# A change to a kernel

A Trainium2 kernel in Tile. Each change is traced through the code before it is run; then its result is given, and at the end why.

## The inputs

The reference program's inputs, by name, type and shape:

~~~text
x: float32 [8, 512, 256]
ctx_1024: float32 [8, 512, 256]
mask_1x1xSxS2_ik0: int32 [1, 1, 512, 512]
g_xattn: float32 [1]
g_ffn: float32 [1]
L0_xattn_wq: float32 [256, 256]
L0_xattn_bq: float32 [256]
L0_xattn_wk: float32 [256, 256]
L0_xattn_bk: float32 [256]
L0_xattn_wv: float32 [256, 256]
L0_xattn_bv: float32 [256]
L0_xattn_wo: float32 [256, 256]
L0_xattn_bo: float32 [256]
L0_ffn_router_w: float32 [256, 8]
L0_ffn_router_b: float32 [8]
L0_ffn_expert_up: float32 [8, 1024, 256]
L0_ffn_expert_down: float32 [8, 256, 1024]
~~~

## The kernel

This version passes the check below.

~~~python
from collections import deque
from contextlib import ExitStack
import concourse.bass as bass
import concourse.tile as tile
from concourse import mybir
from concourse.masks import make_identity
from concourse._compat import with_exitstack
F32 = mybir.dt.float32
I32 = mybir.dt.int32
U32 = mybir.dt.uint32
AF = mybir.ActivationFunctionType
ALU = mybir.AluOpType
AX = mybir.AxisListType
PSUM = bass.MemoryType.PSUM
P = 128
B, S, D = 8, 512, 256
H, DH = 16, 16
E, FF = 8, 1024
DC = D // P
QT = S // P
FC = FF // P
EPS = 1e-5
NEG = -1e9
RSQRT_MAGIC = 1597463007.0
@with_exitstack
def flamingo_layer(ctx: ExitStack, tc: tile.TileContext, a: dict, out: bass.AP):
    nc = tc.nc
    const = ctx.enter_context(tc.tile_pool(name="const", bufs=1))
    keep = ctx.enter_context(tc.tile_pool(name="keep", bufs=1))
    wpool = ctx.enter_context(tc.tile_pool(name="experts", bufs=2))
    def fixed(shape, name, dtype=F32):
        return const.tile(shape, dtype, tag=name, name=name)
    xs = [keep.tile([P, QT, D], F32, tag=f"x{b}", name=f"x{b}") for b in range(B)]
    x2T = [keep.tile([P, DC, S], F32, tag=f"x2T{b}", name=f"x2T{b}") for b in range(B)]
    comb = [keep.tile([P, QT, E], F32, tag=f"comb{b}", name=f"comb{b}") for b in range(B)]
    def token_rows(ap, b):
        return ap[b * S : (b + 1) * S, :].rearrange("(t p) d -> p t d", p=P)
    def load_x(b):
        nc.sync.dma_start(out=xs[b], in_=token_rows(a["x"], b))
    experts = {}
    def load_expert(e):
        up = wpool.tile([P, DC, FF], F32, tag="up", name=f"up{e}")
        down = wpool.tile([P, FC, D], F32, tag="down", name=f"down{e}")
        nc.sync.dma_start(out=up, in_=a["upT"][e].rearrange("(c p) f -> p c f", p=P))
        nc.sync.dma_start(out=down, in_=a["downT"][e].rearrange("(c p) d -> p c d", p=P))
        experts[e] = (up, down)
    load_x(0)
    w = {}
    for n in ("wqT", "wkT", "wvT", "woT"):
        w[n] = fixed([P, DC, D], n)
    bq = fixed([P, DC], "bq")
    bk = fixed([P, DC], "bk")
    bv = fixed([P, D], "bv")
    bo = fixed([P, D], "bo")
    rw = fixed([P, DC, E], "rw")
    rb = fixed([P, E], "rb")
    gates = fixed([P, 2], "gates")
    tg = fixed([P, 2], "tg")
    def load_w(n):
        nc.sync.dma_start(out=w[n], in_=a[n].rearrange("(c p) d -> p c d", p=P))
    nc.gpsimd.dma_start(out=bq, in_=a["bq"])
    nc.gpsimd.dma_start(out=bk, in_=a["bk"])
    nc.gpsimd.dma_start(out=bv, in_=a["bv"].partition_broadcast(P))
    nc.gpsimd.dma_start(out=bo, in_=a["bo"].partition_broadcast(P))
    nc.gpsimd.dma_start(out=rb, in_=a["rb"].partition_broadcast(P))
    nc.gpsimd.dma_start(out=gates[:, 0:1], in_=a["g_xattn"].partition_broadcast(P))
    nc.gpsimd.dma_start(out=gates[:, 1:2], in_=a["g_ffn"].partition_broadcast(P))
    nc.gpsimd.dma_start(out=rw, in_=a["rw"].rearrange("(c p) e -> p c e", p=P))
    ident = fixed([P, P], "ident")
    make_identity(nc, ident)
    ones = fixed([P, P], "ones")
    nc.gpsimd.memset(ones, 1.0)
    iota_i = fixed([P, E], "iota_i", I32)
    nc.gpsimd.iota(iota_i, pattern=[[1, E]], base=0, channel_multiplier=0)
    iota = fixed([P, E], "iota")
    nc.vector.tensor_copy(iota, iota_i)
    nc.scalar.activation(tg, gates, AF.Tanh)
    half = fixed([P, 2], "half")
    ident_v = ident.rearrange("p (g r i) -> p g r i", r=2, i=DH)
    for r in range(2):
        nc.vector.tensor_reduce(half[:, r : r + 1], ident_v[:, :, r, :], AX.XY, ALU.add)
    nc.vector.tensor_scalar(half, half, 1.0 / DH**0.5, None, ALU.mult)
    negm = fixed([P, QT, S], "negm")
    qscale = fixed([P, 2, S], "qscale")
    with ExitStack() as att:
        pool = lambda name, bufs, **kw: att.enter_context(tc.tile_pool(name=name, bufs=bufs, **kw))
        p2 = pool("att2", 2)
        p4 = pool("att4", 3)
        small = pool("small", 4)
        ps_s = pool("ps_s", 3, space=PSUM)
        ps_g = pool("ps_g", 3, space=PSUM)
        ps_av = pool("ps_av", 2, space=PSUM)
        def bank(name):
            return ps_g.tile([P, 512], F32, tag="g", name=name)
        ctxs = {}
        def load_ctx(b):
            t = p2.tile([P, DC, S], F32, tag="ctxT", name=f"ctxT{b}")
            nc.sync.dma_start(out=t, in_=a["ctxT"][b].rearrange("(c p) s -> p c s", p=P))
            ctxs[b] = t
        load_w("wkT")
        load_ctx(0)
        load_w("wqT")
        mask_i = p2.tile([P, QT, S], I32, tag="q", name="mask_i")
        nc.sync.dma_start(out=mask_i, in_=a["mask"].rearrange("(t p) k -> p t k", p=P))
        load_w("wvT")
        load_w("woT")
        nc.vector.tensor_scalar(negm, mask_i, 0.0, NEG, ALU.is_equal, ALU.mult)
        some = fixed([P, QT], "some")
        nc.vector.tensor_reduce(some, negm, AX.X, ALU.max)
        nc.vector.tensor_scalar(some, some, NEG / 2, None, ALU.is_gt)
        some_ps = bank("some_ps")
        for t in range(QT):
            diag = small.tile([P, P], F32, tag="diag", name=f"diag{t}")
            nc.vector.tensor_scalar(diag, ident, some[:, t : t + 1], None, ALU.mult)
            nc.tensor.matmul(some_ps[:, t * P : (t + 1) * P], lhsT=ones, rhs=diag, start=True, stop=True)
        for r in range(2):
            nc.vector.tensor_scalar(qscale[:, r, :], some_ps, half[:, r : r + 1], None, ALU.mult)
        def layernorm_scale(b, which):
            nm = f"{which}_{b}"
            mv = small.tile([P, QT, 2], F32, tag="mv", name=f"mv_{nm}")
            for t in range(QT):
                st = small.tile([P, 6], F32, tag="st", name=f"st_{nm}_{t}")
                nc.vector.bn_stats(st, xs[b][:, t, :])
                nc.vector.bn_aggr(mv[:, t, :], st)
            v = small.tile([P, QT], F32, tag="var", name=f"var_{nm}")
            nc.vector.tensor_scalar(v, mv[:, :, 1], EPS, None, ALU.add)
            y = small.tile([P, QT], F32, tag="rstd", name=f"rstd_{nm}")
            nc.vector.tensor_scalar(y.bitcast(I32), v.bitcast(I32), -0.5, RSQRT_MAGIC, ALU.mult, ALU.add)
            for i in range(3):
                yy = small.tile([P, QT], F32, tag="yy", name=f"yy_{nm}_{i}")
                nc.vector.tensor_tensor(yy, y, y, ALU.mult)
                hv = small.tile([P, QT], F32, tag="hv", name=f"hv_{nm}_{i}")
                nc.vector.scalar_tensor_tensor(hv, yy, -0.5, v, ALU.mult, ALU.mult)
                y2 = small.tile([P, QT], F32, tag="rstd", name=f"rstd_{nm}_{i}")
                nc.vector.scalar_tensor_tensor(y2, hv, 1.5, y, ALU.add, ALU.mult)
                y = y2
            return mv, y
        def normalized_T(b, which, dst):
            said = {}
            def stats():
                said["mv"], said["rstd"] = layernorm_scale(b, which)
                said["xn"] = p2.tile([P, QT, D], F32, tag="xn", name=f"xn_{which}_{b}")
            def scale(t):
                nc.vector.tensor_scalar(
                    said["xn"][:, t, :], xs[b][:, t, :],
                    said["mv"][:, t, 0:1], said["rstd"][:, t : t + 1], ALU.subtract, ALU.mult,
                )
            def turn(c):
                ps = bank(f"xnT_ps_{which}_{b}_{c}")
                for t in range(QT):
                    nc.tensor.transpose(ps[:, t * P : (t + 1) * P], said["xn"][:, t, c * P : (c + 1) * P], ident)
                nc.scalar.copy(dst[:, c, :], ps)
            return (
                [stats]
                + [lambda t=t: scale(t) for t in range(QT)]
                + [lambda c=c: turn(c) for c in range(DC)]
            )
        qkv = {}
        def prepare(b):
            xnT = p2.tile([P, DC, S], F32, tag="xnT", name=f"xnT{b}")
            kT = p2.tile([P, DC, S], F32, tag="kT", name=f"kT{b}")
            q = p2.tile([P, 2, DC, S], F32, tag="q", name=f"q{b}")
            v = p2.tile([P, QT, D], F32, tag="v", name=f"v{b}")
            qkv[b] = (q, kT, v)
            ctxT = ctxs[b]
            def project(wt, src, c, name):
                ps = bank(f"{name}_ps_{b}_{c}")
                for dc in range(DC):
                    nc.tensor.matmul(
                        ps, lhsT=w[wt][:, dc, c * P : (c + 1) * P], rhs=src[:, dc, :],
                        start=(dc == 0), stop=(dc == DC - 1),
                    )
                return ps
            def keys(c):
                ps = project("wkT", ctxT, c, "k")
                nc.scalar.activation(kT[:, c, :], ps, AF.Identity, bias=bk[:, c : c + 1])
            def queries(c):
                ps = project("wqT", xnT, c, "q")
                for r in range(2):
                    nc.vector.scalar_tensor_tensor(
                        q[:, r, c, :], ps, bq[:, c : c + 1], qscale[:, r, :], ALU.add, ALU.mult
                    )
            def values(t):
                ps = bank(f"v_ps_{b}_{t}")
                for dc in range(DC):
                    nc.tensor.matmul(
                        ps[:, :D], lhsT=ctxT[:, dc, t * P : (t + 1) * P], rhs=w["wvT"][:, dc, :],
                        start=(dc == 0), stop=(dc == DC - 1),
                    )
                nc.vector.tensor_tensor(v[:, t, :], ps[:, :D], bv, ALU.add)
            return (
                [lambda c=c: keys(c) for c in range(DC)]
                + normalized_T(b, "a", xnT)
                + [lambda c=c: queries(c) for c in range(DC)]
                + [lambda t=t: values(t) for t in range(QT)]
            )
        def over_e(ap):
            return ap.unsqueeze(2).to_broadcast([P, QT, E])
        def over_t(ap):
            return ap.unsqueeze(1).to_broadcast([P, QT, E])
        def finish(b):
            def route():
                def t3(name, dtype=F32):
                    return small.tile([P, QT, E], dtype, tag=name, name=f"{name}{b}", bufs=2)
                def t2(name):
                    return small.tile([P, QT], F32, tag=name, name=f"{name}{b}", bufs=2)
                ps = bank(f"route_ps{b}")
                for t in range(QT):
                    for dc in range(DC):
                        nc.tensor.matmul(
                            ps[:, t * E : (t + 1) * E], lhsT=x2T[b][:, dc, t * P : (t + 1) * P], rhs=rw[:, dc, :],
                            start=(dc == 0), stop=(dc == DC - 1),
                        )
                lg = t3("lg")
                nc.vector.tensor_tensor(
                    lg, ps[:, : QT * E].rearrange("p (t e) -> p t e", e=E), over_t(rb), ALU.add
                )
                mx = t2("mx")
                nc.vector.tensor_reduce(mx, lg, AX.X, ALU.max)
                nc.vector.tensor_tensor(lg, lg, over_e(mx), ALU.subtract)
                pr = t3("pr")
                nc.scalar.activation(pr, lg, AF.Exp)
                sm = t2("sm")
                nc.vector.tensor_reduce(sm, pr, AX.X, ALU.add)
                rs = t2("rs")
                nc.vector.reciprocal(rs, sm)
                nc.vector.tensor_tensor(pr, pr, over_e(rs), ALU.mult)
                top = t3("top")
                idx = t3("idx", U32)
                for t in range(QT):
                    nc.vector.max(top[:, t, :], pr[:, t, :])
                    nc.vector.max_index(idx[:, t, :], top[:, t, :], pr[:, t, :])
                ix = t3("ix")
                nc.vector.tensor_copy(ix, idx)
                parts = []
                for i in range(2):
                    c = t3(f"pick{i}")
                    nc.vector.tensor_tensor(c, over_t(iota), over_e(ix[:, :, i]), ALU.is_equal)
                    nc.vector.tensor_tensor(c, c, over_e(top[:, :, i]), ALU.mult)
                    parts.append(c)
                nc.vector.tensor_tensor(comb[b], parts[0], parts[1], ALU.add)
                nc.vector.tensor_scalar(comb[b], comb[b], tg[:, 1:2], None, ALU.mult)
            return normalized_T(b, "f", x2T[b]) + [route]
        def scores(b, t, h, rowsum):
            q, kT, _ = qkv[b]
            c, j, r = h // 8, (h % 8) // 2, h % 2
            lo = 32 * j
            ps = ps_s.tile([P, S], F32, tag="s", name=f"s_{b}_{t}_{h}")
            nc.tensor.matmul(
                ps, lhsT=q[lo : lo + 32, r, c, t * P : (t + 1) * P], rhs=kT[lo : lo + 32, c, :],
                start=True, stop=True,
            )
            pe = p4.tile([P, S], F32, tag="pe", name=f"pe_{b}_{t}_{h}", bufs=5)
            nmax = small.tile([P, 1], F32, tag="nmax", name=f"nmax_{b}_{t}_{h}", bufs=6)
            nc.vector.tensor_tensor_reduce(
                pe, ps, negm[:, t, :], scale=-1.0, scalar=3.0e38, op0=ALU.add, op1=ALU.min, accum_out=nmax
            )
            nc.scalar.activation(pe, pe, AF.Exp, bias=nmax, scale=-1.0, accum_out=rowsum[:, h : h + 1])
            return pe
        def weigh(b, t, h, pe, av, on_scalar):
            _, _, v = qkv[b]
            ps = bank(f"pT_ps_{b}_{t}_{h}")
            for k in range(QT):
                nc.tensor.transpose(ps[:, k * P : (k + 1) * P], pe[:, k * P : (k + 1) * P], ident)
            pT = p4.tile([P, S], F32, tag="pT", name=f"pT_{b}_{t}_{h}")
            if on_scalar:
                nc.scalar.copy(pT, ps)
            else:
                nc.vector.tensor_copy(pT, ps)
            for k in range(QT):
                nc.tensor.matmul(
                    av[:, h * DH : (h + 1) * DH], lhsT=pT[:, k * P : (k + 1) * P],
                    rhs=v[:, k, h * DH : (h + 1) * DH], start=(k == 0), stop=(k == QT - 1),
                )
        def project_out(b, t, av, rowsum):
            said = {}
            def norm():
                rinv = small.tile([P, H], F32, tag="rinv", name=f"rinv_{b}_{t}")
                nc.vector.reciprocal(rinv, rowsum)
                o = p2.tile([P, H, DH], F32, tag="o", name=f"o_{b}_{t}")
                nc.vector.tensor_tensor(
                    o, av.rearrange("p (h d) -> p h d", d=DH), rinv.unsqueeze(2).to_broadcast([P, H, DH]), ALU.mult
                )
                said["o"] = o.rearrange("p h d -> p (h d)")
            def turn():
                ps = bank(f"oT_ps_{b}_{t}")
                for c in range(DC):
                    nc.tensor.transpose(ps[:, c * P : (c + 1) * P], said["o"][:, c * P : (c + 1) * P], ident)
                oT = p2.tile([P, DC, P], F32, tag="oT", name=f"oT_{b}_{t}")
                nc.scalar.copy(oT.rearrange("p c q -> p (c q)"), ps[:, :D])
                said["oT"] = oT
            def add():
                ps = bank(f"proj_ps_{b}_{t}")
                for c in range(DC):
                    nc.tensor.matmul(
                        ps[:, :D], lhsT=said["oT"][:, c, :], rhs=w["woT"][:, c, :],
                        start=(c == 0), stop=(c == DC - 1),
                    )
                y = p2.tile([P, D], F32, tag="y", name=f"y_{b}_{t}")
                nc.vector.tensor_tensor(y, ps[:, :D], bo, ALU.add)
                nc.vector.scalar_tensor_tensor(
                    xs[b][:, t, :], y, tg[:, 0:1], xs[b][:, t, :], ALU.mult, ALU.add
                )
            return [norm, turn, add]
        ORDER = [8 * c + 2 * j + r for c in range(2) for r in range(2) for j in range(4)]
        BEHIND = 2
        waiting = deque()
        steps = deque()
        def second_stage():
            args, last = waiting.popleft()
            weigh(*args)
            if last is not None:
                soon.extend(project_out(*last))
        soon = deque()
        for step in prepare(0):
            step()
        n = 0
        for b in range(B):
            if b + 1 < B:
                load_x(b + 1)
                load_ctx(b + 1)
            if b == 1:
                load_expert(0)
                load_expert(1)
            later = deque(prepare(b + 1)) if b + 1 < B else deque()
            for t in range(QT):
                rowsum = small.tile([P, H], F32, tag="rowsum", name=f"rowsum_{b}_{t}")
                av = ps_av.tile([P, D], F32, tag="av", name=f"av_{b}_{t}")
                for i, h in enumerate(ORDER):
                    pe = scores(b, t, h, rowsum)
                    last = (b, t, av, rowsum) if i == H - 1 else None
                    waiting.append(((b, t, h, pe, av, n % 2 == 0), last))
                    n += 1
                    if len(waiting) > BEHIND:
                        second_stage()
                    if soon:
                        soon.popleft()()
                        if not soon and t == 0 and b > 0:
                            steps.extend(finish(b - 1))
                    elif steps and n % 2:
                        steps.popleft()()
                    elif later and t > 0 and n % 2:
                        later.popleft()()
            while steps:
                steps.popleft()()
            while later:
                later.popleft()()
        while waiting:
            second_stage()
        while soon:
            soon.popleft()()
        for step in finish(B - 1):
            step()
    with tc.tile_pool(name="hT", bufs=2) as hpool, tc.tile_pool(
        name="ps_h", bufs=4, space=PSUM
    ) as ps_h, tc.tile_pool(name="ps_o", bufs=4, space=PSUM) as ps_o:
        def go_up(e, b):
            up = experts[e][0]
            hT = hpool.tile([P, FC, S], F32, tag="hT", name=f"hT_{e}_{b}")
            for f in range(FC):
                ps = ps_h.tile([P, S], F32, tag="h", name=f"h_ps_{e}_{b}_{f}")
                for dc in range(DC):
                    nc.tensor.matmul(
                        ps, lhsT=up[:, dc, f * P : (f + 1) * P], rhs=x2T[b][:, dc, :],
                        start=(dc == 0), stop=(dc == DC - 1),
                    )
                nc.scalar.activation(hT[:, f, :], ps, AF.Gelu)
            return hT
        def go_down(e, b, hT):
            down = experts[e][1]
            for t in range(QT):
                ps = ps_o.tile([P, D], F32, tag="o", name=f"o_ps_{e}_{b}_{t}")
                for f in range(FC):
                    nc.tensor.matmul(
                        ps, lhsT=hT[:, f, t * P : (t + 1) * P], rhs=down[:, f, :],
                        start=(f == 0), stop=(f == FC - 1),
                    )
                nc.vector.scalar_tensor_tensor(
                    xs[b][:, t, :], ps, comb[b][:, t, e : e + 1], xs[b][:, t, :], ALU.mult, ALU.add
                )
            if e == E - 1:
                nc.sync.dma_start(out=token_rows(out, b), in_=xs[b])
        behind = None
        for e in range(E):
            for b in range(B):
                hT = go_up(e, b)
                if behind is not None:
                    go_down(*behind)
                    if b == 0 and 0 < e < E - 1:
                        load_expert(e + 1)
                behind = (e, b, hT)
        go_down(*behind)
def kernel(**inputs):
    import numpy as np
    import concourse.bacc as bacc
    from concourse.bass_utils import run_bass_kernel_spmd
    def flat(name, *shape):
        return np.ascontiguousarray(inputs[name]).reshape(*shape)
    def turned(name, *axes):
        return np.ascontiguousarray(np.asarray(inputs[name]).transpose(*axes))
    given = {
        "x": flat("x", B * S, D),
        "ctxT": turned("ctx_1024", 0, 2, 1),
        "mask": flat("mask_1x1xSxS2_ik0", S, S),
        "g_xattn": flat("g_xattn", 1),
        "g_ffn": flat("g_ffn", 1),
        "wqT": turned("L0_xattn_wq", 1, 0),
        "wkT": turned("L0_xattn_wk", 1, 0),
        "wvT": turned("L0_xattn_wv", 1, 0),
        "woT": turned("L0_xattn_wo", 1, 0),
        "bq": np.ascontiguousarray(flat("L0_xattn_bq", DC, P).T),
        "bk": np.ascontiguousarray(flat("L0_xattn_bk", DC, P).T),
        "bv": flat("L0_xattn_bv", D),
        "bo": flat("L0_xattn_bo", D),
        "rw": flat("L0_ffn_router_w", D, E),
        "rb": flat("L0_ffn_router_b", E),
        "upT": turned("L0_ffn_expert_up", 0, 2, 1),
        "downT": turned("L0_ffn_expert_down", 0, 2, 1),
    }
    nc = bacc.Bacc("TRN2", target_bir_lowering=False, num_devices=1)
    arrays, args = {}, {}
    for name, v in given.items():
        arrays[f"in_{name}"] = v
        args[name] = nc.dram_tensor(f"in_{name}", v.shape, mybir.dt.from_np(v.dtype), kind="ExternalInput").ap()
    out = nc.dram_tensor("out_0", (B * S, D), F32, kind="ExternalOutput").ap()
    with tile.TileContext(nc) as tc:
        flamingo_layer(tc, args, out)
    r = run_bass_kernel_spmd(nc, [arrays], core_ids=[0])
    return r.results[0]["out_0"].reshape(B, S, D)
~~~

## The check

Each version is built for the chip and then run in the instruction-level simulator with its race detector on. The run must end, and the outputs must be finite and agree with the reference within bounds. A version can fail by a data race, a semaphore race, a deadlock, NaN or inf, wrong values, a read of memory that it has not written, or a refusal by the build. The simulator fills memory that was never written with NaN and refuses most reads of bytes that still belong to an earlier tile. Tile gives a tile its slot at its first write; tiles of one tag take their slots in the order in which the code first writes them, while other ready work may be reordered; a deadlock over slots is found when the kernel is built. The race detector takes semaphore waits and drains, with what follows from them, as order. Queue order serves between TensorE's matmuls and transposes, except in the row-tile case below; on another engine it does not order a compute instruction's write after an earlier compute instruction's read, whatever the distance. It also counts as data races, when nothing orders them, two engines on one PSUM bank and 32-partition quadrant, reads included; two matmuls from different row tiles of one tiling mode into one bank and quadrant; and two Pool instructions in which different Q7 cores both read or both write the same 16 partitions, the cores being counted from each operand's start partition. A wait on an engine's compute instruction covers its earlier compute instructions. Most reads of SBUF or PSUM bytes last written under another tensor's name are refused, padding included.

## Change 1, to the kernel above

~~~diff
--- before.py
+++ after.py
@@ -27,7 +27,7 @@
     nc = tc.nc
     const = ctx.enter_context(tc.tile_pool(name="const", bufs=1))
     keep = ctx.enter_context(tc.tile_pool(name="keep", bufs=1))
-    wpool = ctx.enter_context(tc.tile_pool(name="experts", bufs=2))
+    first = ctx.enter_context(tc.tile_pool(name="expert0", bufs=1))
     def fixed(shape, name, dtype=F32):
         return const.tile(shape, dtype, tag=name, name=name)
     xs = [keep.tile([P, QT, D], F32, tag=f"x{b}", name=f"x{b}") for b in range(B)]
@@ -38,9 +38,9 @@
     def load_x(b):
         nc.sync.dma_start(out=xs[b], in_=token_rows(a["x"], b))
     experts = {}
-    def load_expert(e):
-        up = wpool.tile([P, DC, FF], F32, tag="up", name=f"up{e}")
-        down = wpool.tile([P, FC, D], F32, tag="down", name=f"down{e}")
+    def load_expert(e, pool):
+        up = pool.tile([P, DC, FF], F32, tag="up", name=f"up{e}")
+        down = pool.tile([P, FC, D], F32, tag="down", name=f"down{e}")
         nc.sync.dma_start(out=up, in_=a["upT"][e].rearrange("(c p) f -> p c f", p=P))
         nc.sync.dma_start(out=down, in_=a["downT"][e].rearrange("(c p) d -> p c d", p=P))
         experts[e] = (up, down)
@@ -87,6 +87,7 @@
         p2 = pool("att2", 2)
         p4 = pool("att4", 3)
         small = pool("small", 4)
+        vpool = pool("values", 1)
         ps_s = pool("ps_s", 3, space=PSUM)
         ps_g = pool("ps_g", 3, space=PSUM)
         ps_av = pool("ps_av", 2, space=PSUM)
@@ -97,6 +98,9 @@
             t = p2.tile([P, DC, S], F32, tag="ctxT", name=f"ctxT{b}")
             nc.sync.dma_start(out=t, in_=a["ctxT"][b].rearrange("(c p) s -> p c s", p=P))
             ctxs[b] = t
+        vals = [vpool.tile([P, QT, H, 2 * DH], F32, tag=f"v{i}", name=f"v{i}") for i in range(2)]
+        for t in vals:
+            nc.gpsimd.memset(t[:, :, :, DH:], 1.0)
         load_w("wkT")
         load_ctx(0)
         load_w("wqT")
@@ -139,7 +143,7 @@
             said = {}
             def stats():
                 said["mv"], said["rstd"] = layernorm_scale(b, which)
-                said["xn"] = p2.tile([P, QT, D], F32, tag="xn", name=f"xn_{which}_{b}")
+                said["xn"] = p2.tile([P, QT, D], F32, tag="xn", name=f"xn_{which}_{b}", bufs=1)
             def scale(t):
                 nc.vector.tensor_scalar(
                     said["xn"][:, t, :], xs[b][:, t, :],
@@ -157,10 +161,10 @@
             )
         qkv = {}
         def prepare(b):
-            xnT = p2.tile([P, DC, S], F32, tag="xnT", name=f"xnT{b}")
+            xnT = p2.tile([P, DC, S], F32, tag="xnT", name=f"xnT{b}", bufs=1)
             kT = p2.tile([P, DC, S], F32, tag="kT", name=f"kT{b}")
             q = p2.tile([P, 2, DC, S], F32, tag="q", name=f"q{b}")
-            v = p2.tile([P, QT, D], F32, tag="v", name=f"v{b}")
+            v = vals[b % 2]
             qkv[b] = (q, kT, v)
             ctxT = ctxs[b]
             def project(wt, src, c, name):
@@ -187,7 +191,10 @@
                         ps[:, :D], lhsT=ctxT[:, dc, t * P : (t + 1) * P], rhs=w["wvT"][:, dc, :],
                         start=(dc == 0), stop=(dc == DC - 1),
                     )
-                nc.vector.tensor_tensor(v[:, t, :], ps[:, :D], bv, ALU.add)
+                nc.vector.tensor_tensor(
+                    v[:, t, :, :DH], ps[:, :D].rearrange("p (h d) -> p h d", d=DH),
+                    bv.rearrange("p (h d) -> p h d", d=DH), ALU.add,
+                )
             return (
                 [lambda c=c: keys(c) for c in range(DC)]
                 + normalized_T(b, "a", xnT)
@@ -241,51 +248,61 @@
                 nc.vector.tensor_tensor(comb[b], parts[0], parts[1], ALU.add)
                 nc.vector.tensor_scalar(comb[b], comb[b], tg[:, 1:2], None, ALU.mult)
             return normalized_T(b, "f", x2T[b]) + [route]
-        def scores(b, t, h, rowsum):
+        def scores(b, h, t):
             q, kT, _ = qkv[b]
             c, j, r = h // 8, (h % 8) // 2, h % 2
             lo = 32 * j
-            ps = ps_s.tile([P, S], F32, tag="s", name=f"s_{b}_{t}_{h}")
+            ps = ps_s.tile([P, S], F32, tag="s", name=f"s_{b}_{h}_{t}")
             nc.tensor.matmul(
                 ps, lhsT=q[lo : lo + 32, r, c, t * P : (t + 1) * P], rhs=kT[lo : lo + 32, c, :],
                 start=True, stop=True,
             )
-            pe = p4.tile([P, S], F32, tag="pe", name=f"pe_{b}_{t}_{h}", bufs=5)
-            nmax = small.tile([P, 1], F32, tag="nmax", name=f"nmax_{b}_{t}_{h}", bufs=6)
+            pe = p4.tile([P, S], F32, tag="pe", name=f"pe_{b}_{h}_{t}", bufs=5)
+            nmax = small.tile([P, 1], F32, tag="nmax", name=f"nmax_{b}_{h}_{t}", bufs=6)
             nc.vector.tensor_tensor_reduce(
                 pe, ps, negm[:, t, :], scale=-1.0, scalar=3.0e38, op0=ALU.add, op1=ALU.min, accum_out=nmax
             )
-            nc.scalar.activation(pe, pe, AF.Exp, bias=nmax, scale=-1.0, accum_out=rowsum[:, h : h + 1])
+            nc.scalar.activation(pe, pe, AF.Exp, bias=nmax, scale=-1.0)
             return pe
-        def weigh(b, t, h, pe, av, on_scalar):
-            _, _, v = qkv[b]
-            ps = bank(f"pT_ps_{b}_{t}_{h}")
+        def turn_weights(b, h, t, pe, pT, on_vector):
+            ps = bank(f"pT_ps_{b}_{h}_{t}")
             for k in range(QT):
                 nc.tensor.transpose(ps[:, k * P : (k + 1) * P], pe[:, k * P : (k + 1) * P], ident)
-            pT = p4.tile([P, S], F32, tag="pT", name=f"pT_{b}_{t}_{h}")
-            if on_scalar:
-                nc.scalar.copy(pT, ps)
+            src = ps.rearrange("p (k q) -> p k q", q=P)
+            dst = pT[:, :, t * P : (t + 1) * P]
+            if on_vector:
+                nc.vector.tensor_copy(dst, src)
             else:
-                nc.vector.tensor_copy(pT, ps)
-            for k in range(QT):
-                nc.tensor.matmul(
-                    av[:, h * DH : (h + 1) * DH], lhsT=pT[:, k * P : (k + 1) * P],
-                    rhs=v[:, k, h * DH : (h + 1) * DH], start=(k == 0), stop=(k == QT - 1),
-                )
-        def project_out(b, t, av, rowsum):
+                nc.scalar.copy(dst, src)
+        def weigh(b, h, k, pT, av):
+            lo = 32 * ((h % 8) // 2)
+            nc.tensor.matmul(
+                av[lo : lo + 32, :], lhsT=qkv[b][2][:, k, h, :], rhs=pT[:, k, :], start=(k == 0), stop=(k == QT - 1)
+            )
+        def divide(b, c, r, av, o):
             said = {}
-            def norm():
-                rinv = small.tile([P, H], F32, tag="rinv", name=f"rinv_{b}_{t}")
-                nc.vector.reciprocal(rinv, rowsum)
-                o = p2.tile([P, H, DH], F32, tag="o", name=f"o_{b}_{t}")
+            def fetch():
+                said["raw"] = p2.tile([P, S], F32, tag="raw", name=f"raw_{b}_{c}_{r}")
+                nc.scalar.copy(said["raw"], av)
+            def turn():
+                ps = bank(f"o_ps_{b}_{c}_{r}")
+                for t in range(QT):
+                    nc.tensor.transpose(ps[:, t * P : (t + 1) * P], said["raw"][:, t * P : (t + 1) * P], ident)
+                parts = ps.rearrange("p (t j i) -> p t j i", t=QT, i=2 * DH)
+                rinv = small.tile([P, QT, 4], F32, tag="rinv", name=f"rinv_{b}_{c}_{r}")
+                nc.vector.reciprocal(rinv, parts[:, :, :, DH])
                 nc.vector.tensor_tensor(
-                    o, av.rearrange("p (h d) -> p h d", d=DH), rinv.unsqueeze(2).to_broadcast([P, H, DH]), ALU.mult
-                )
-                said["o"] = o.rearrange("p h d -> p (h d)")
+                    o.rearrange("p t (c j r) d -> p t c j r d", c=2, r=2)[:, :, c, :, r, :],
+                    parts[:, :, :, :DH], rinv.unsqueeze(3).to_broadcast([P, QT, 4, DH]), ALU.mult,
+                )
+            return [fetch, turn]
+        def project_out(b, t, o):
+            said = {}
             def turn():
+                row = o[:, t].rearrange("p h d -> p (h d)")
                 ps = bank(f"oT_ps_{b}_{t}")
                 for c in range(DC):
-                    nc.tensor.transpose(ps[:, c * P : (c + 1) * P], said["o"][:, c * P : (c + 1) * P], ident)
+                    nc.tensor.transpose(ps[:, c * P : (c + 1) * P], row[:, c * P : (c + 1) * P], ident)
                 oT = p2.tile([P, DC, P], F32, tag="oT", name=f"oT_{b}_{t}")
                 nc.scalar.copy(oT.rearrange("p c q -> p (c q)"), ps[:, :D])
                 said["oT"] = oT
@@ -301,17 +318,25 @@
                 nc.vector.scalar_tensor_tensor(
                     xs[b][:, t, :], y, tg[:, 0:1], xs[b][:, t, :], ALU.mult, ALU.add
                 )
-            return [norm, turn, add]
-        ORDER = [8 * c + 2 * j + r for c in range(2) for r in range(2) for j in range(4)]
+            return [turn, add]
         BEHIND = 2
-        waiting = deque()
-        steps = deque()
-        def second_stage():
-            args, last = waiting.popleft()
-            weigh(*args)
-            if last is not None:
-                soon.extend(project_out(*last))
-        soon = deque()
+        GROUPS = [(c, r) for c in range(2) for r in range(2)]
+        scored, weighing = deque(), deque()
+        soon, steps = deque(), deque()
+        def second_stage(n):
+            b, h, t, pe, pT, av, o = scored.popleft()
+            turn_weights(b, h, t, pe, pT, n % 3 == 0)
+            if t == QT - 1:
+                weighing.extend((b, h, k, pT, av, o) for k in range(QT))
+        def third_stage():
+            b, h, k, pT, av, o = weighing.popleft()
+            weigh(b, h, k, pT, av)
+            if k == QT - 1 and h % 8 >= 6:
+                soon.extend(divide(b, h // 8, h % 2, av, o))
+                if (h // 8, h % 2) == GROUPS[-1]:
+                    for t in range(QT):
+                        soon.extend(project_out(b, t, o))
+                    soon.extend(finish(b))
         for step in prepare(0):
             step()
         n = 0
@@ -319,39 +344,36 @@
             if b + 1 < B:
                 load_x(b + 1)
                 load_ctx(b + 1)
+                steps.extend(prepare(b + 1))
             if b == 1:
-                load_expert(0)
-                load_expert(1)
-            later = deque(prepare(b + 1)) if b + 1 < B else deque()
-            for t in range(QT):
-                rowsum = small.tile([P, H], F32, tag="rowsum", name=f"rowsum_{b}_{t}")
-                av = ps_av.tile([P, D], F32, tag="av", name=f"av_{b}_{t}")
-                for i, h in enumerate(ORDER):
-                    pe = scores(b, t, h, rowsum)
-                    last = (b, t, av, rowsum) if i == H - 1 else None
-                    waiting.append(((b, t, h, pe, av, n % 2 == 0), last))
-                    n += 1
-                    if len(waiting) > BEHIND:
-                        second_stage()
-                    if soon:
-                        soon.popleft()()
-                        if not soon and t == 0 and b > 0:
-                            steps.extend(finish(b - 1))
-                    elif steps and n % 2:
-                        steps.popleft()()
-                    elif later and t > 0 and n % 2:
-                        later.popleft()()
+                load_expert(0, first)
+            o = p2.tile([P, QT, H, DH], F32, tag="o", name=f"o{b}", bufs=1)
+            for c, r in GROUPS:
+                av = ps_av.tile([P, S], F32, tag="av", name=f"av_{b}_{c}_{r}")
+                for j in range(4):
+                    h = 8 * c + 2 * j + r
+                    pT = p2.tile([P, QT, S], F32, tag="pT", name=f"pT_{b}_{h}")
+                    for t in range(QT):
+                        scored.append((b, h, t, scores(b, h, t), pT, av, o))
+                        if weighing:
+                            third_stage()
+                        if len(scored) > BEHIND:
+                            second_stage(n)
+                        n += 1
+                        if soon:
+                            soon.popleft()()
+                        elif steps:
+                            steps.popleft()()
             while steps:
                 steps.popleft()()
-            while later:
-                later.popleft()()
-        while waiting:
-            second_stage()
+        while scored:
+            second_stage(n)
+            n += 1
+        while weighing:
+            third_stage()
         while soon:
             soon.popleft()()
-        for step in finish(B - 1):
-            step()
-    with tc.tile_pool(name="hT", bufs=2) as hpool, tc.tile_pool(
+    with tc.tile_pool(name="expert", bufs=2) as rest, tc.tile_pool(name="hT", bufs=2) as hpool, tc.tile_pool(
         name="ps_h", bufs=4, space=PSUM
     ) as ps_h, tc.tile_pool(name="ps_o", bufs=4, space=PSUM) as ps_o:
         def go_up(e, b):
@@ -382,12 +404,12 @@
                 nc.sync.dma_start(out=token_rows(out, b), in_=xs[b])
         behind = None
         for e in range(E):
+            if e + 1 < E:
+                load_expert(e + 1, rest)
             for b in range(B):
                 hT = go_up(e, b)
                 if behind is not None:
                     go_down(*behind)
-                    if b == 0 and 0 < e < E - 1:
-                        load_expert(e + 1)
                 behind = (e, b, hT)
         go_down(*behind)
 def kernel(**inputs):
~~~

### Trace

1. The diff, in order.
 - `wpool` (bufs=2) becomes `first`, pool "expert0", bufs=1; `load_expert` takes a pool.
 - Pool `values` with fixed tiles `v0`, `v1` [P,4,16,32], whose upper 16 columns per head are set to 1.0 on Pool.
 - Tag `xn` gets bufs=1; tag `xnT` gets bufs=1; `v = vals[b % 2]`.
 - `values` writes `v[:, t, :, :DH]`.
 - `scores` loses `rowsum`; `weigh` splits into `turn_weights` (writes pT per head, [P,4,512]) and a transposed `weigh` into `av[lo:lo+32, :]`.
 - `divide` (tags `raw`, `rinv`, `o`) replaces `norm`; `project_out` keeps two steps.
 - The loop becomes heads outer, t inner, with queues `scored`, `weighing`, `soon`, `steps`; `finish(b)` now goes onto `soon`, `prepare(b+1)` onto `steps`.
 - Pool `expert` (bufs=2) in the second phase; `load_expert(e + 1, rest)` comes before each expert's loop.

2. Space in bytes per partition, attention phase. const: 8192 weights, 8192 negm, 4096 qscale, 2048 bv/bo, 1024 ident/ones, 352 small ones = 23904. keep: 32768 + 32768 + 1024 = 66560. expert0: 16384. att2: ctxT 8192, q 16384, xn 4096, xnT 4096, kT 8192, raw 4096, o 4096, pT 16384, oT 2048, y 2048 = 69632. pe 10240. values 16384. small: diag 2048, six tags of 128 = 768, nmax 192, rinv 256, seven route tags 1792, three more 192 = 5248. The sum is 208352. The Trainium skill's SBUF page gives about 208 KiB usable, 212992. The old version summed the same way gives 208608, so this one is smaller by 256. The second phase is 106848 + 32768 + 32768. PSUM stays 3 + 3 + 2 = 8 banks. Space closes.

3. Does `weigh` break accumulation? lhsT is [128,32], rhs [128,512], output 32 partitions at 32j, one full bank. Four heads of a group use j = 0..3, so four quadrants. The skill's PSUM page clears `has_written` per bank and written quadrant, and M=32 covers just one. All contract over 128 partitions, so there is one row tile. `start` at k=0 to `stop` at k=3 runs whole for each head. This closes.

4. Are the ones written and the v rows in range? `memset(t[:, :, :, DH:], 1.0)` writes 16..31; `values` writes 0..15 for all t before any `weigh` of that b in code. Transposed, row 32j+16 of `av` holds the row sum, and `parts[:, :, :, DH]` reads it per head j. In `o`, head 8c+2j+r matches `(c j r)`. `reciprocal` and `tensor_tensor` each take one PSUM input. Values close.

5. Suspicion: does a single `xn` slot survive the interleaving of `prepare` and `finish`? Both use `normalized_T`, whose steps are stats, scale 0..3, turn 0..1. First count the queues. An iteration i (64 per b) pushes item i, runs `third_stage` if `weighing`, then `second_stage` if more than 2 are scored. So item i is turned at iteration i+2. A head's t=3 item, 4m+3, is turned at 4m+5, and its four weighs run at 4m+6..4m+9.

6. b=0: `steps` holds `prepare(1)`, 2 + 1 + 4 + 2 + 2 + 4 = 15 entries. `soon` first gets something when group 0 ends: item 15 turned at 17, weighs at 18..21, divide appended at 21. The steps ran at iterations 0..14 without interruption. So `xn_a_1` is written and fully read before anything else. Group 1 ends at 37, group 2 at 53; each adds two entries, popped in two iterations. `soon` is empty from 55.

7. b=1: `steps.extend(prepare(2))`. The last head of b=0 has item 63, turned at global iteration 65, b=1's iteration 1. Its weighs run at 66..69, iterations 2..5. Iterations 0..4 find `soon` empty and pop: keys 0, keys 1, stats, scale 0, scale 1 of `prepare(2)`. So `xn_a_2` has been first written, by `said["xn"][:, 0, :]`, and holds the only `xn` slot.

8. Iteration 5: `third_stage` runs first, k == 3, h = 15, so (1,1) is `GROUPS[-1]`. `soon` receives divide (2), project_out (8), `finish(0)` (8). `if soon:` goes before `elif steps:`. Iterations 5 and 6 divide, 7..14 project, 15 is stats of "f" for b=0, 16 is scale 0, which first writes `xn_f_0`. Iterations 17..19 are scales 1..3; 20 and 21 turns into `xnT_ps_f_0_0` and `_1`; 22 route. At 21 group 0 of b=1 adds its divide, run at 23 and 24. Only from 25 on do scale 2, scale 3 and the turns of `prepare(2)` come.

9. Can `xn_f_0` get a slot? The slot belongs to `xn_a_2` until all its accessors finish, among them turn 0 and turn 1 of `prepare(2)`, coded at about iterations 27 and 28. A reorder of ready work could in principle bring those forward. Test it: they write `bank("xnT_ps_a_2_c")`, tag "g". Tiles of tag "g" are first written in code order, and `xnT_ps_f_0_0` is coded earlier, at iteration 20. That bank is first written by a transpose reading `xn_f_0`.
 The ring is: scale 0 of `xn_f_0` waits for `xn_a_2`'s release; the release waits for the turn into `xnT_ps_a_2_0`; that bank's first write waits for the first write of `xnT_ps_f_0_0`; that transpose waits for scale 0 of `xn_f_0`. No outside event breaks it. With two `xn` slots as before, `xn_f_0` would have had its own.

10. Does some other line drain `steps` before? `while steps: steps.popleft()()` runs only after all 64 iterations of a b. At the end of b=0 `steps` was already empty. The order is fixed by Python, so the ring is in every schedule.

11. Remaining places. `xnT` bufs=1: first written in turn 0, read by that b's queries; `finish` writes x2T instead, so no interleaving. `o` bufs=1: `o1` is first written at iteration 24, after project_out(0) at 7..14. pT's two slots: head m+2 is first written at 4m+10, after head m's last weigh at 4m+9. The second phase's expert slots: `load_expert(2)` at the head of e=1 waits on nothing of expert 1's partner but is a fresh slot; at e=2, expert 3 reuses expert 1's slot, whose last `go_down` is coded after the load, but its hT and PSUM tags do not depend on expert 3's load until later. These close.

12. Forecast: the slot ring of step 9 is certain and appears when the schedule is built, before any simulation. Nothing met earlier was found. The version should fail as a deadlock over tag `xn`.

Verdict before the run: it deadlocks (chance of passing: 4 in 100).

### Result

The version deadlocked.

~~~text
DeadlockException: Deadlock detected!
Tile ctxT4_3474 (needed by I-3475, InstDMACopy from kernel.py::99) is waiting for a slot of tag 'ctxT' of pool 'att2' (bufs=2); all of that tag's slots are held by ctxT2_1226, ctxT3_2352.
Tile xn_f_0_1584 (needed by I-1600, InstTensorScalarPtr from kernel.py::148) is waiting for a slot of tag 'xn' of pool 'att2' (bufs=1); all of that tag's slots are held by xn_a_2_1320.
Tile pe_1_5_0_1754 (needed by I-1756, InstCustomDveAnt from kernel.py::262) is waiting for a slot of tag 'pe' of pool 'att4' (bufs=5); all of that tag's slots are held by pe_1_1_3_1631, pe_1_3_0_1646, pe_1_3_1_1665, pe_1_3_2_1684, pe_1_3_3_1738.
Tile s_1_5_3_1801 (needed by I-1802, InstMatmult from kernel.py::256) is waiting for a slot of tag 's' of pool 'ps_s' (bufs=3); all of that tag's slots are held by s_1_5_0_1752, s_1_5_1_1773, s_1_5_2_1787.
If the tiles on a line above must be live at the same time, raise bufs= for their tag or give some of them another tag.
  line 448, in kernel: with tile.TileContext(nc) as tc:
~~~

## Trying a fix

Step 9 found this ring: `xn_f_0_1584` waits for the one `xn` slot held by `xn_a_2_1320`. The setting line is `soon.extend(finish(b))`, which overtakes a begun `prepare`. A repair must keep the two whole and serial; the FIFO `steps` does this without a second 4096-byte buffer.

~~~diff
--- before.py
+++ after.py
@@ -337,5 +337,5 @@
                     for t in range(QT):
                         soon.extend(project_out(b, t, o))
-                    soon.extend(finish(b))
+                    steps.extend(finish(b))
         for step in prepare(0):
             step()
@@ -374,4 +374,6 @@
         while soon:
             soon.popleft()()
+        while steps:
+            steps.popleft()()
     with tc.tile_pool(name="expert", bufs=2) as rest, tc.tile_pool(name="hT", bufs=2) as hpool, tc.tile_pool(
         name="ps_h", bufs=4, space=PSUM
~~~

`finish(0)` now follows all 15 entries of `prepare(2)`, so each `xn` is last read before the next is written. `project_out(0)` still precedes it through `soon`; the 23 entries end near iteration 34, and the added drain runs `finish(7)`. `values` of `prepare(2)` follow iteration 23, after the last weigh of b=0. Space is unchanged at 208352. What remains is a hidden fault in the new `divide` or in the expert reload, which looks unlikely. Chance of passing: 86 in 100.

The patched version passed the check.

The run confirms that one FIFO queue removes the deadlock and that nothing the check reports was hidden behind it; nothing was run on a chip. It cures the fault and gives up early routing: `finish(0)` ends at iteration 34, not 22. "A repair must keep the two whole and serial" is too strong: a second `xn` buffer totals 212448 bytes, under about 208 KiB, untried. `values` of `prepare(2)` start at iteration 23; "follow" is off by one.

## Why change 1 failed

The rule given with the check decides it: a tile gets its slot at its first write, and tiles of one tag are first written in code order. A single slot is therefore safe in code order only if each tile's last access is coded before the next tile's first write; "g" kept other ready work from curing a breach.

Before the change `xn` had two slots. `finish(b - 1)` was queued on `steps` at t == 0, and `later` ran only at t > 0 with `steps` empty, so `finish` and `prepare` never interleaved.

On a chip. The build stops while the instructions are being ordered, so no program exists and nothing reaches a chip.

The trace in hindsight. Steps 7 to 9 decided it, and their counts hold against the code: 15 entries of `prepare(2)`, five run before iteration 5, first scale of `finish(0)` at 16, first turn at 20. The message bears out that no reordering freed the slot, the doubt that step 9 raised. Step 9's remark that two `xn` slots would have avoided the wait was not run. The forecast of a deadlock was right, and the patched version's pass agrees with steps 2, 3, 4 and 11, which closed the other places.

To carry over. When a tag is cut to one slot and its users are fed from two queues of steps, run the queues by hand to see whether one user can start between another's first write and last read, then check whether any other wait, such as a shared tag's first-write order, closes the ring.
